# A change to a kernel

A Trainium2 kernel in raw Bass. Each change is traced through the code before it is run; then its result is given, and at the end why.

## The inputs

From the reference program:

~~~python
kernel_name = 'mk_seq_postln_d1_jaxref_r4_ab91af'
_drawn_inputs = setup_inputs
def setup_inputs(seed: int=0):
    np.random.seed(seed)
    _w = jnp.asarray
    def _L0_attn_setup():
        import jax, jax.numpy as jnp
        import numpy as np
        H, HKV, HD = (16, 4, 128)
        def _rope(x, cos, sin):
            xr = x.reshape(*x.shape[:-1], HD // 2, 2)
            a, b = (xr[..., 0], xr[..., 1])
            c = cos[None, :, None, :]
            s = sin[None, :, None, :]
            return jnp.stack([a * c - b * s, a * s + b * c], axis=-1).reshape(x.shape)
        key = jax.random.key(seed)
        ks = jax.random.split(key, 5)
        B, T, C = (2, 512, 512)
        std = 0.02
        return {'x': jax.random.normal(ks[0], (B, T, C), jnp.float32), 'Wq': jax.random.normal(ks[1], (C, H * HD), jnp.float32) * std, 'bq': jnp.zeros((H * HD,), jnp.float32), 'Wk': jax.random.normal(ks[2], (C, HKV * HD), jnp.float32) * std, 'bk': jnp.zeros((HKV * HD,), jnp.float32), 'Wv': jax.random.normal(ks[3], (C, HKV * HD), jnp.float32) * std, 'bv': jnp.zeros((HKV * HD,), jnp.float32), 'Wo': jax.random.normal(ks[4], (H * HD, C), jnp.float32) * std, 'bo': jnp.zeros((C,), jnp.float32)}
    _L0_attn_in = _L0_attn_setup()
    def _L0_ffn_setup():
        import jax, jax.numpy as jnp
        import numpy as np
        TOP_K = 8
        CAPACITY = 256
        key = jax.random.key(seed)
        k1, k2, k3, k4 = jax.random.split(key, 4)
        B, S, H, E, I = (2, 256, 512, 64, 192)
        hidden_states = jax.random.normal(k1, (B, S, H), dtype=jnp.float32)
        router_weight = jax.random.normal(k2, (E, H), dtype=jnp.float32) * 0.02
        gate_up_proj = jax.random.normal(k3, (E, H, 2 * I), dtype=jnp.float32) * 0.02
        down_proj = jax.random.normal(k4, (E, I, H), dtype=jnp.float32) * 0.02
        return {'hidden_states': hidden_states, 'router_weight': router_weight, 'gate_up_proj': gate_up_proj, 'down_proj': down_proj}
    _L0_ffn_in = _L0_ffn_setup()
    _d = {'L0_attn_x': _L0_attn_in['x'], 'L0_attn_Wq': _L0_attn_in['Wq'], 'L0_attn_bq': _L0_attn_in['bq'], 'L0_attn_Wk': _L0_attn_in['Wk'], 'L0_attn_bk': _L0_attn_in['bk'], 'L0_attn_Wv': _L0_attn_in['Wv'], 'L0_attn_bv': _L0_attn_in['bv'], 'L0_attn_Wo': _L0_attn_in['Wo'], 'L0_attn_bo': _L0_attn_in['bo'], 'L0_ffn_router_weight': _L0_ffn_in['router_weight'], 'L0_ffn_gate_up_proj': _L0_ffn_in['gate_up_proj'], 'L0_ffn_down_proj': _L0_ffn_in['down_proj']}
    _x0 = _d['L0_attn_x']
    _d['L0_attn_x'] = jax.random.normal(jax.random.fold_in(jax.random.key(seed), 1), (1, 2048, 512), dtype=_x0.dtype)
    del _x0
    return _d
def setup_inputs(seed=0):
    import zlib
    import numpy as np
    out = dict(_drawn_inputs(seed))
    spreads = {'L0_attn_bq': (0.0, 0.8),
     'L0_attn_bk': (0.0, 0.8),
     'L0_attn_bv': (0.0, 0.1),
     'L0_attn_bo': (0.0, 0.1)}
    factors = {'L0_attn_Wq': 3.572,
     'L0_attn_Wk': 3.514,
     'L0_ffn_router_weight': 5.471,
     'L0_ffn_gate_up_proj': 4.936,
     'L0_ffn_down_proj': 4.934}
    for name, (base, spread) in spreads.items():
        noise = np.random.default_rng([zlib.crc32(name.encode()), seed]).standard_normal(out[name].shape)
        drawn = base * np.exp(spread * noise) if base else spread * noise
        out[name] = jnp.asarray(drawn.astype(out[name].dtype))
    for name, factor in factors.items():
        out[name] = (out[name] * factor).astype(out[name].dtype)
    return out
~~~

## The kernel

This version passes the check below. Parts that the changes do not touch are left out, as marked.

~~~python
from contextlib import ExitStack
from dataclasses import dataclass
from typing import Callable
import numpy as np
import concourse.bass as bass
from concourse import mybir
F32 = mybir.dt.float32
F32R = mybir.dt.float32r
BF16 = mybir.dt.bfloat16
I32 = mybir.dt.int32
U32 = mybir.dt.uint32
ALU = mybir.AluOpType
ACT = mybir.ActivationFunctionType
AX_X = mybir.AxisListType.X
P = 128
T = 2048
C = 512
H, HKV, HD = 16, 4, 128
G = H // HKV
E, TOPK, CAP = 64, 8, 256
I = 192
IT = I - P
NB = T // P
# ... lines 24 to 26 left out
MASKED = -1.0e30
HI, LO = 0, 1
SLOTS = E * CAP
CH = CAP // P
WO_EARLY = 12
def loop(eng, n, body):
    body(0, True)
    with eng.Fori(1, n) as i:
        body(i, False)
def wait_alone(eng, passed, sem, value):
    eng.wait_ge(sem, value)
    eng.sem_inc(passed, 1)
# ... lines 39 to 47 left out
class Place:
    def __init__(self, nc, prefix, base):
        self.nc, self.prefix, self.base, self.end = nc, prefix, base, 0
    def __call__(self, name, shape, dt=F32, kb=None):
        at = self.end if kb is None else int(kb * 1024)
# ... lines 53 to 57 left out
        self.end = at + -(-size // 32) * 32
        return self.nc.alloc_sbuf_tensor_at(self.prefix + name, shape, dt, offset=self.base + at)
def stage_project(nc, passed, x, wqk, wv, bv, cos, sin, ident_d, qk_d, v_d):
    NH = H + HKV
    with ExitStack() as ctx:
        def sb(name, shape, dt=F32):
            return ctx.enter_context(nc.sbuf_tensor("p1_" + name, shape, dt))
        def ps(name, shape):
            return ctx.enter_context(nc.psum_tensor("p1_" + name, shape, F32))
        def sem(name):
            return ctx.enter_context(nc.semaphore("p1_" + name))
# ... lines 69 to 92 left out
        ident_in, const_in, bv_in = sem("ident_in"), sem("const_in"), sem("bv_in")
# ... lines 94 to 106 left out
        def _(sp):
# ... lines 108 to 113 left out
            def load_x(tb, k):
                sp.wait_ge(xt_done, tb - 1)
                sp.dma_start(xraw[k][:], x[bass.ds(tb * P, P), :]).then_inc(x_in[k], 16)
            def store_v(tb, k):
                sp.wait_ge(v_lo, tb + 1)
                sp.dma_start(v_d[bass.ds(tb, 1)].rearrange("o j p h d -> p (o j) h d"),
# ... lines 120 to 124 left out
            sp.dma_start(cosT[:], cos).then_inc(const_in, 16)
            sp.dma_start(sinT[:], sin).then_inc(const_in, 16)
            with sp.Fori(2, NB // 2) as i:
# ... lines 128 to 132 left out
            def head_step(i, first, last=False):
                for k in range(2):
                    n = i * 2 + k
                    if not last:
                        sp.wait_ge(w_lo, n + 1)
                        sp.dma_start(w_raw[k][:], wqk[bass.ds(n + 2, 1)].rearrange("o p m -> (o p) m")
                                     ).then_inc(w_in[k], 16)
                    for t in range(NT):
                        sp.wait_ge(q_lo, n * NT + (t + 1))
                        sp.dma_start(qk_d[bass.ds(n, 1), :, t].rearrange("o p h t -> (o p) h t"),
                                     qout[k][:, t].bitcast(F32)).then_inc(q_out[k], 16)
            with sp.Fori(0, NH // 2 - 1) as i:
                head_step(i, False)
            head_step(NH // 2 - 1, False, last=True)
# ... lines 147 to 150 left out
        def _(pe):
            def transposes(tb, k, i, early):
                pe.wait_ge(x_in[k], i * 16 + 16)
                if not early:
                    pe.wait_ge(xt_lo, tb - 1)
                for c in range(NC):
                    last = nc.tensor.transpose(pt[k][:, c, :], xraw[k][:, c * P:(c + 1) * P], ident[:])
                last.then_inc(xt_done, 1)
            def project_v(tb, k, early):
                pe.wait_ge(xt_lo, tb + 1)
                if not early:
                    pe.wait_ge(v_full, tb - 1)
                for n, (a, b) in enumerate(split3(xt[k], wv_s)):
                    for c in range(NC):
                        last = nc.tensor.matmul(pv[k][:], a[:, c, :], b[:, c * C:(c + 1) * C],
                                                start=(n == 0 and c == 0), stop=(n == 2 and c == NC - 1))
                last.then_inc(v_mm, 1)
# ... lines 168 to 174 left out
            with pe.Fori(1, NB // 2 - 1) as i:
# ... lines 176 to 182 left out
            def head_step(i, first):
                for k in range(2):
                    n = i * 2 + k
                    pe.wait_ge(w_lo, n + 1)
                    for t in range(NT):
# ... lines 188 to 192 left out
                        for m, (a, b) in enumerate(split3(w_s[k], xT)):
                            for c in range(NC):
                                last = nc.tensor.matmul(pq[t][:], a[:, c * P:(c + 1) * P],
                                                        b[:, c, t * 512:(t + 1) * 512],
                                                        start=(m == 0 and c == 0), stop=(m == 2 and c == NC - 1))
                        last.then_inc(q_mm, 1)
            loop(pe, NH // 2, head_step)
        @block.scalar
        def _(act):
# ... lines 202 to 204 left out
            def x_hi(tb, k, early):
                act.wait_ge(xt_done, tb + 1)
                if not early:
# ... lines 208 to 211 left out
            def v_hi_part(tb, k, i, early):
                act.wait_ge(v_full, tb + 1)
                if not early:
# ... lines 215 to 222 left out
            with act.Fori(1, NB // 2 - 1) as i:
# ... lines 224 to 226 left out
            def weights_hi(n, k, i, early):
                act.wait_ge(w_in[k], i * 16 + 16)
                if not early:
                    act.wait_ge(q_mm, n * NT - NT)
                    act.wait_ge(q_swap, n * NT - NT)
                nc.scalar.copy(bias[k][:], w_raw[k][:, NC * P:])
                nc.scalar.copy(w_s[k][HI][:], w_raw[k][:, 0:NC * P]).then_inc(w_hi, 1)
            def swap(q, n, k, t, early):
                act.wait_ge(q_mm, q + 1)
                if not early:
# ... lines 237 to 243 left out
            def q_hi_part(q, k, t, i, early):
                act.wait_ge(q_rot, q + 1)
                if t == 0 and not early:
                    act.wait_ge(q_out[k], i * (16 * NT))
                nc.scalar.copy(qout[k][:, t, HI, :], qr[t][:]).then_inc(q_hi, 1)
            weights_hi(0, 0, 0, True)
            for k in range(2):
                v_hi_part(NB - 2 + k, k, NB // 2 - 1, False)
            def head_step(i, first, last=False):
                for k in range(2):
                    n = i * 2 + k
                    for t in range(NT):
# ... lines 256 to 259 left out
                        elif k > 0:
                            q_hi_part(q - 2, 0, t + NT - 2, i, first)
                        elif not first:
                            q_hi_part(q - 2, 1, t + NT - 2, i, False)
                        if t == 0 and not (last and k == 1):
                            weights_hi(n + 1, 1 - k, i + k, first and k == 0)
            head_step(0, True)
            with act.Fori(1, NH // 2 - 1) as i:
                head_step(i, False)
            head_step(NH // 2 - 1, False, last=True)
# ... lines 270 to 272 left out
        def _(dve):
# ... lines 274 to 282 left out
            def keep_lo(tb, k):
                dve.wait_ge(xt_lo, tb + 1)
                nc.vector.tensor_copy(xT[LO][:, :, bass.ds(tb * P, P)], xt[k][LO][:].bitcast(F32)).then_inc(lo_kept, 1)
            def v_bias(tb, k, early):
                dve.wait_ge(v_mm, tb + 1)
                if not early:
                    dve.wait_ge(v_lo, tb - 1)
                nc.vector.tensor_tensor(vfull[k][:], pv[k][:], bv_b[:], ALU.add).then_inc(v_full, 1)
# ... lines 291 to 297 left out
            def step(i, first):
                for k in range(2):
                    tb = i * 2 + k
                    x_lo(tb + 2, k)
                    v_bias(tb, k, first)
                    keep_lo(tb + 2, k)
                    v_lo_part(tb, k)
            step(0, True)
            with dve.Fori(1, NB // 2 - 1) as i:
                step(i, False)
# ... lines 308 to 312 left out
            def rotate(q, n, head, t, first):
# ... lines 314 to 317 left out
                nc.vector.scalar_tensor_tensor(rc[k][:], pq[t][:], bias_v[head][:], cosT[:, cols], ALU.add, ALU.mult)
                nc.vector.tensor_tensor(rs[k][:], sw[k][:], sinT[:, cols], ALU.mult).then_inc(q_prod, 1)
            def join(q, t, first):
# ... lines 321 to 323 left out
                wait_alone(dve, passed, q_prod, q + 1)
                nc.vector.tensor_tensor(qr[t][:], rc[k][:], rs[k][:], ALU.add).then_inc(q_rot, 1)
# ... lines 326 to 333 left out
            dve.wait_ge(const_in, 32)
            def head_step(i, first, last=False):
                for k in range(2):
                    n = i * 2 + k
                    for t in range(NT):
# ... lines 339 to 341 left out
                        elif k > 0:
                            q_lo_part(n * NT + (t - 2), 0, t + NT - 2)
                        elif not first:
                            q_lo_part(n * NT + (t - 2), 1, t + NT - 2)
                        join(n * NT + t, t, first and k == 0)
                        if t == 0 and not (last and k == 1):
                            weights_lo(n + 1, 1 - k)
            head_step(0, True)
            with dve.Fori(1, NH // 2 - 1) as i:
                head_step(i, False)
            head_step(NH // 2 - 1, False, last=True)
# ... lines 353 to 355 left out
        def _(pool):
            def keep_hi(i, first):
                for k in range(2):
                    wait_alone(pool, passed, xt_hi, i * 2 + (k + 1))
                    nc.gpsimd.tensor_copy(xT[HI][:, :, bass.ds((i * 2 + k) * P, P)], xt[k][HI][:].bitcast(F32)
                                          ).then_inc(hi_kept, 1)
            loop(pool, NB // 2, keep_hi)
def stage_attend(nc, passed, ident_d, mask_d, qk_d, v_d, o_d, wo, wo_raw, wo_in):
# ... lines 364 to 380 left out
    before, last_use = {}, {}
# ... lines 382 to 386 left out
    with ExitStack() as ctx:
        def sb(name, shape, dt=F32):
            return ctx.enter_context(nc.sbuf_tensor("p2_" + name, shape, dt))
        def ps(name, shape):
            return ctx.enter_context(nc.psum_tensor("p2_" + name, shape, F32))
        def sem(name):
            return ctx.enter_context(nc.semaphore("p2_" + name))
# ... lines 394 to 411 left out
        S = ps("S", [P, 2, 1024])
        TP = [ps(f"TP{k}", [P, 4, P]) for k in range(2)]
        O = [ps(f"O{k}", [P, 2, P]) for k in range(2)]
        const_in, const_ready = sem("const_in"), sem("const_ready")
# ... lines 416 to 421 left out
        den_ready, inv_ready, normed = sem("den_ready"), sem("inv_ready"), sem("normed")
# ... lines 423 to 427 left out
        def load_q(sp, j, tc):
            sp.dma_start(q[tc % 2][:].bitcast(F32), qk_d[bass.ds(j * G, G), :, tc]
                         .rearrange("g p h t -> p g h t")).then_inc(q_in[tc % 2], 16)
        def load_next(sp, j):
            sp.dma_start(k_next[:].bitcast(F32), qk_d[bass.ds(j + H, 1), :, 0].rearrange("o p h t -> (o p) h t")
                         ).then_inc(next_in, 16)
            sp.dma_start(v_next[:].bitcast(F32), v_d[0:4, bass.ds(j, 1)].rearrange("b o p h d -> (o p) b h d")
                         ).then_inc(next_in, 16)
        def load_k(sp, j, c):
            sp.dma_start(kT[:, c].bitcast(F32), qk_d[bass.ds(j + H, 1), :, c].rearrange("o p h t -> (o p) h t")
                         ).then_inc(k_in[c], 16)
        def load_v(sp, j, c):
            sp.dma_start(v[:, c * 4:(c + 1) * 4, :, :].bitcast(F32), v_d[c * 4:(c + 1) * 4, bass.ds(j, 1)]
# ... lines 441 to 444 left out
        def steps(eng, step, tail):
            def body(j, first):
                for i in range(U):
                    step(j, i, first)
            loop(eng, HKV, body)
            for i in range(U, U + tail + 1):
                step(HKV - 1, i, False)
        @block.sync
        def _(sp):
            sp.dma_start(ident[:], ident_d).then_inc(const_in, 16)
            sp.dma_start(maskf[:], mask_d).then_inc(const_in, 16)
# ... lines 456 to 458 left out
            def store(j, p):
                b, g = blk(2 * p), 2 * p % G
                sp.wait_ge(o_lo, j * PAIRS + (p + 1 + FREE))
                sp.dma_start(o_d[b, :, bass.ds(j, 1), g:g + 2].rearrange("p o g h t -> p (o g) h t"),
                             oT[p % 2][:].bitcast(F32)).then_inc(o_out[p % 2], 16)
            def head(j, first=False, last=False):
# ... lines 465 to 473 left out
                for p in range(PAIRS - 2):
# ... lines 475 to 479 left out
                    if p == 5 and not last:
# ... lines 481 to 483 left out
                    if p in (6, 14, 22):
# ... lines 485 to 488 left out
                        elif not last:
                            load_q(sp, j + 1, 0)
            head(0, first=True)
            with sp.Fori(1, HKV - 1) as j:
                head(j)
            sp.dma_start(wo_raw[:], wo[:, 0:WO_EARLY, :]).then_inc(wo_in, 16)
            head(HKV - 1, last=True)
# ... lines 496 to 500 left out
        def _(pe):
            def scores(j, u, a, first):
# ... lines 503 to 505 left out
                elif u % 16 == 0 and a == 0:
# ... lines 507 to 524 left out
            def turn(j, back, u, t):
                if t % 2 == 0:
                    pe.wait_ge(normed, j * SG[U] + (SG[u] + t // 2 + 1 - back * SG[U]))
# ... lines 528 to 532 left out
            def weigh(j, back, p, part, half=None):
# ... lines 534 to 537 left out
                if part == 0 and half != 1:
                    if p == 0:
                        pe.wait_ge(v_first, j + 1)
                    elif p % 8 == 0:
# ... lines 542 to 544 left out
                for s in range(mid, hi) if half == 1 else range(lo, mid):
                    for n, (x, y) in enumerate(split3([v[:, s, h, :] for h in (HI, LO)],
# ... lines 547 to 551 left out
                        elif p == PAIRS - 1 and s == cut - 1 and n == 2:
                            mm.then_inc(v_free, 1)
            def step(j, i, first):
                at = lagged(i, LAG, first)
                turns = [(j, at[1], at[0], t) for t in range(ntr(at[0]))] if at and i < U + LAG else []
                at = lagged(i, WEIGH, first)
                halves = [None]
                if len(turns) > 2 and (i >= U or ngrp(i) == 1):
                    halves = [0, 1]
                if i < U and len(halves) == 1:
                    scores(j, i, 0, first)
                if len(halves) == 2:
                    weigh(j, at[1], at[0] // 2, at[0] % 2, 0)
                for args in turns[0:2]:
                    turn(*args)
                if i < U and len(halves) == 2:
                    scores(j, i, 0, first)
                if i < U and ngrp(i) == 2:
                    scores(j, i, 1, first)
                if at and i < U + WEIGH:
                    weigh(j, at[1], at[0] // 2, at[0] % 2, halves[-1])
                for args in turns[2:]:
                    turn(*args)
            pe.wait_ge(const_ready, 2)
            steps(pe, step, WEIGH - 1)
        @block.scalar
        def _(act):
            act.wait_ge(const_in, 32)
# ... lines 580 to 603 left out
            def step(j, i, first):
                at = lagged(i, OUT, first)
                if at and i % 2 == OUT % 2:
                    out_hi(j, at[1], at[0] // 2, first)
                at = lagged(i, LAG, first)
                turns = [(j, at[1], at[0], t) for t in range(ntr(at[0]))] if at and i < U + LAG else []
                for a in range(2):
                    for args in turns[2 * a:2 * a + 2]:
                        p_hi(*args)
                    if i < U and a < ngrp(i):
                        exp(j, i, a)
            steps(act, step, OUT - 2)
        @block.vector
        def _(dve):
# ... lines 618 to 626 left out
            def row_max(j, u, a):
# ... lines 628 to 631 left out
                r = nc.vector.reduce_max(out[:, k:k + 1], S[:, score_group(u, a), 0:w], AX_X, negate=True)
# ... lines 633 to 637 left out
            def recip(j, back, u):
# ... lines 639 to 642 left out
                else:
                    nc.vector.scalar_tensor_tensor(den[:, k:k + 1], rsum[:, k, 0:1], part[:, k:k + 1], rsum[:, k, 1:2],
                                                   ALU.mult, ALU.add).then_inc(den_ready, 1)
# ... lines 646 to 658 left out
            def step(j, i, first):
                if i == 0:
                    take_k(j)
                if i == (0 if first else WEIGH - 1):
                    take_v(j, first)
                at = lagged(i, OUT, first)
                if at and i % 2 == OUT % 2:
                    out_lo(j, at[1], at[0] // 2)
                former, at = lagged(i, 1, first), lagged(i, LAG, first)
                turns = [(j, at[1], at[0], t) for t in range(ntr(at[0]))] if at and i < U + LAG else []
                if i < U:
                    row_max(j, i, 0)
                if former and i < U + 1:
                    recip(j, former[1], former[0])
                for args in turns[0:2]:
                    p_lo(*args)
                if i < U and ngrp(i) == 2:
                    row_max(j, i, 1)
                for args in turns[2:]:
                    p_lo(*args)
            steps(dve, step, OUT - 2)
        @block.gpsimd
        def _(pool):
            def step(j, first):
                for u in range(U):
                    k = u % KEEP
                    wait_alone(pool, passed, inv_ready, j * U + (u + 1))
                    for a in range(ngrp(u)):
                        cols = slice(a * 1024, min(width(u), a * 1024 + 1024))
                        scale = part[:, k:k + 1] if a < ngrp(u) - 1 else 1.0
                        nc.gpsimd.tensor_scalar(prob[k][:, cols], prob[k][:, cols], inv[:, k:k + 1], scale,
                                                ALU.mult, ALU.mult).then_inc(normed, 1)
            loop(pool, HKV, step)
def stage_route(nc, base, ident, sems, passed, x, wo, bo, rw, ident_d, lower_d, o_d, x1_d, sum_d, slot_d, wo_raw, wo_in):
    with ExitStack() as ctx:
        sb = Place(nc, "p3_", base)
        def ps(name, shape):
            return ctx.enter_context(nc.psum_tensor("p3_" + name, shape, F32))
        def sem(name):
            return sems.enter_context(nc.semaphore("p3_" + name))
        PARTS = 4
# ... lines 700 to 706 stand in the diff
        iota_e = sb("iota_e", [P, E])
        pair = [sb(f"pair{k}", [P, TOPK, 2]) for k in range(2)]
        zero = sb("zero", [P, C])
        xr = [sb(f"xr{k}", [P, C]) for k in range(2)]
        xb = [sb(f"xb{k}", [P, C]) for k in range(2)]
        h = [sb(f"h{k}", [P, C]) for k in range(2)]
        st = sb("st", [P, 6])
        mv = sb("mv", [P, 2])
        sd, rstd = sb("sd", [P, 1]), sb("rstd", [P, 1])
        x1 = [sb(f"x1{k}", [P, C]) for k in range(2)]
        x1T = sb("x1T", [P, NC, P])
# ... lines 718 to 724 stand in the diff
        pos = sb("pos", [P, TOPK])
        slot, over, wk = sb("slot", [P, TOPK]), sb("over", [P, TOPK]), sb("wk", [P, TOPK])
        slot_i = [sb(f"slot_i{k}", [P, TOPK], U32) for k in range(2)]
        assert sb.end <= 138 * 1024
        acc = [ps(f"acc{k}", [P, C]) for k in range(2)]
        xtp = ps("xtp", [P, NC, P])
        lg = ps("lg", [P, E])
        cum = ps("cum", [P, E])
        tot = ps("tot", [P, E])
        const_in, zeroed, ones_ready = sem("const_in"), sem("zeroed"), sem("ones_ready")
        blank_out, spare_out = sem("blank_out"), sem("spare_out")
        wo_last_in, wo_hi, wo_lo = sem("wo_last_in"), sem("wo_hi"), sem("wo_lo")
        ot_in = [[sem(f"ot_in{k}{s}") for s in range(2)] for k in range(2)]
        xr_in = [sem(f"xr_in{k}") for k in range(2)]
        biased, projected, normed = sem("biased"), sem("projected"), sem("normed")
        norm_step, choose_step, place_step = sem("norm_step"), sem("choose_step"), sem("place_step")
        var_ready, sd_ready = sem("var_ready"), sem("sd_ready")
        x1_out = [sem(f"x1_out{k}") for k in range(2)]
        sum_out = [sem(f"sum_out{k}") for k in range(2)]
# ... lines 744 to 750 stand in the diff
            for s in range(2):
                sp.dma_start(ot[k][:, s * H // 2:(s + 1) * H // 2].bitcast(F32),
                             o_d[bass.ds(b, 1), :, s * HKV // 2:(s + 1) * HKV // 2]
                             .rearrange("o p j g h t -> (o p) (j g) h t")).then_inc(ot_in[k][s], 16)
            sp.dma_start(xr[k][:], x[bass.ds(b * P, P), :]).then_inc(xr_in[k], 16)
        def sync(sp, load_weights):
            load_block(sp, 0, 0)
            sp.dma_start(wo_last[:], wo[:, WO_EARLY:, :]).then_inc(wo_last_in, 16)
            sp.dma_start(bo_b[:], bo.partition_broadcast(P)).then_inc(const_in, 16)
            sp.dma_start(ident[:], ident_d).then_inc(const_in, 16)
            sp.dma_start(rwT[:], rw).then_inc(const_in, 16)
            sp.dma_start(lower[:], lower_d[:, 0:P]).then_inc(const_in, 16)
            load_block(sp, 1, 1)
            sp.dma_start(slot_d.rearrange("(p s) o -> p (s o)", p=P), lower_d[:, P:]).then_inc(blank_out, 16)
            sp.wait_ge(zeroed, 1)
            for n in range(CH):
                rows = slice(T + n * P, T + (n + 1) * P)
                sp.dma_start(x1_d[rows, :], zero[:]).then_inc(spare_out, 16)
                for k in range(2):
                    sp.dma_start(sum_d[k][rows, :], zero[:]).then_inc(spare_out, 16)
            def step(i, last=False):
                for k in range(2):
                    b = i * 2 + k
                    if not last:
                        sp.wait_ge(projected, b + 1)
                        sp.wait_ge(biased, b + 1)
                        load_block(sp, b + 2, k)
                    sp.wait_ge(normed, b + 1)
                    sp.dma_start(x1_d[bass.ds(b * P, P), :], x1[k][:]).then_inc(x1_out[k], 16)
                    sp.dma_start(sum_d[0][bass.ds(b * P, P), :], x1[k][:]).then_inc(sum_out[k], 16)
                    sp.dma_start(sum_d[1][bass.ds(b * P, P), :], zero[:]).then_inc(spare_out, 16)
            with sp.Fori(0, 3) as i:
                step(i)
            sp.wait_ge(wo_lo, PARTS)
            load_weights(sp)
            with sp.Fori(3, NB // 2 - 1) as i:
                step(i)
            step(NB // 2 - 1, last=True)
            sp.wait_ge(spare_out, (3 * CH + NB) * 16)
            for k in range(2):
                sp.wait_ge(x1_out[k], 16 * (NB // 2))
                sp.wait_ge(sum_out[k], 16 * (NB // 2))
# ... lines 793 to 798 stand in the diff
                        pe.wait_ge(wo_lo, n // PART + 1)
                    for m, (a, w) in enumerate(split3([ot[k][:, n, s, :] for s in (HI, LO)],
                                                      [wo_s[s][:, n, :] for s in (HI, LO)])):
                        mm = nc.tensor.matmul(acc[k][:], a, w, start=(n == 0 and m == 0), stop=(n == H - 1 and m == 2))
                if n == H - 1:
                    mm.then_inc(projected, 1)
            def turn(b, k, early):
                pe.wait_ge(normed, b + 1)
# ... lines 807 to 812 stand in the diff
                    mm = nc.tensor.transpose(xtp[:, c, :], x1[k][:, c * P:(c + 1) * P], ident[:])
                mm.then_inc(turned, 1)
            def logits(b, early):
                pe.wait_ge(copied, b + 1)
                if not early:
                    pe.wait_ge(topped, b)
                for c in range(NC):
                    mm = nc.tensor.matmul(lg[:], x1T[:, c, :], rwT[:, c, :], start=(c == 0), stop=(c == NC - 1))
# ... lines 821 to 827 stand in the diff
                    b = i * 2 + k
# ... lines 829 to 846 stand in the diff
        def scalar(act, weights_hi):
            act.wait_ge(wo_in, 16)
            for n in range(PARTS):
                part = slice(n * H // PARTS, (n + 1) * H // PARTS)
                if n == PARTS - 1:
                    act.wait_ge(wo_last_in, 16)
                nc.scalar.copy(wo_s[HI][:, part, :], wo_part(n)).then_inc(wo_hi, 1)
            def step(i, first, last=False):
                for k in range(2):
# ... lines 856 to 869 stand in the diff
            for i in (NB // 2 - 2, NB // 2 - 1):
                step(i, False, last=True)
        def vector(dve, weights_lo):
            nc.vector.memset(zero[:], 0.0).then_inc(zeroed, 1)
            nc.vector.memset(ones[:], 1.0).then_inc(ones_ready, 1)
            nc.vector.memset(eps[:], EPS)
            nc.vector.memset(count[:], 0.0)
            for n in range(PARTS):
                part = slice(n * H // PARTS, (n + 1) * H // PARTS)
# ... lines 879 to 885 stand in the diff
                    at[0] += 1
                    assert at[0] <= links
                    ins.then_inc(done, 1)
                    wait_alone(dve, passed, done, b * links + at[0])
                return link
# ... lines 891 to 897 stand in the diff
                dve.wait_ge(sd_ready, b + 1)
                link(nc.vector.reciprocal(rstd[:], sd[:]))
                if not early:
                    dve.wait_ge(x1_out[k], i * 16)
# ... lines 902 to 907 stand in the diff
                link(nc.vector.max(top[:], lg[:]))
                link(nc.vector.max_index(topi[:], top[:], lg[:]))
                nc.vector.tensor_scalar(ntop[:], top[:, 0:1], -1.0, None, ALU.mult).then_inc(topped, 1)
# ... lines 911 to 917 stand in the diff
            def place(b, k, i, early):
                link = chain(place_step, 4, b)
                dve.wait_ge(summed, b + 1)
                link(nc.vector.tensor_tensor(posn[:], cum[:], count[:], ALU.add))
                nc.vector.tensor_tensor(count[:], tot[:], count[:], ALU.add)
                link(nc.vector.tensor_tensor(pick[:], hot[:], posn[:].unsqueeze(1).to_broadcast([P, TOPK, E]), ALU.mult))
                link(nc.vector.tensor_reduce(pos[:], pick[:], AX_X, ALU.add))
                nc.vector.tensor_scalar(over[:], pos[:], float(CAP), float(2 * SLOTS), ALU.is_ge, ALU.mult)
# ... lines 926 to 988 stand in the diff
    PARTS = 4
    with ExitStack() as ctx:
        sb = Place(nc, "p4_", base)
        def ps(name, shape):
            return ctx.enter_context(nc.psum_tensor("p4_" + name, shape, F32))
        def sem(name):
            return sems.enter_context(nc.semaphore("p4_" + name))
        WCOLS = NC * GU + C
        w_raw = [sb(f"w_raw{k}", [P, WCOLS], kb=183 + 8 * k) for k in range(2)]
        t_raw = sb("t_raw", [P, C])
        t_x = [sb(f"t_x{k}", [P, C], F32R) for k in range(2)]
        w_s = [[sb(f"w{k}{s}", [P, WCOLS], F32R, kb=138 + 16 * k + 8 * (s == "l")) for s in "hl"] for k in range(2)]
        xg = [[sb(f"xg{k}{c}", [P, C]) for c in range(CH)] for k in range(2)]
        table = sb("table", [P, P, 2])
        columns = [sb(f"columns{n}", [P, P]) for n in range(2)]
        tokT = sb("tokT", [P, E, CH], U32)
        gateT = sb("gateT", [P, E, CH])
        assert sb.end <= 183 * 1024
        xT = [sb(f"xT{s}", [P, NC, CAP], F32R, kb=1 + 4 * (s == "l")) for s in "hl"]
        sg, sgt = sb("sg", [P, CAP]), sb("sgt", [P, CAP])
        h = [sb(f"h{k}", [P, 2, CAP]) for k in range(2)]
        h_s = [[sb(f"h{k}{s}", [P, 2, CAP], F32R) for s in "hl"] for k in range(2)]
        y = [[sb(f"y{k}{c}", [P, C]) for c in range(CH)] for k in range(2)]
        assert sb.end <= 33 * 1024
# ... lines 1013 to 1015 left out
        py = [ps(f"py{c}", [P, C]) for c in range(CH)]
# ... lines 1017 to 1050 left out
        def sync(sp):
            sp.dma_start(table[:], slot_d.rearrange("(p s) o -> p s o", p=P)).then_inc(table_in, 16)
# ... lines 1053 to 1141 left out
        def weights_hi(act, b):
            if b in (NB - 4, NB - 3):
                gate_up_hi(act, b - (NB - 4))
            if b == NB - 2:
                down_hi(act, 0)
                down_hi(act, 1)
                rests_hi(act, 0)
# ... lines 1149 to 1280 left out
        def gpsimd(pool):
            def gather(e):
# ... lines 1283 to 1285 left out
                for c in range(CH):
                    nc.gpsimd.indirect_dma_start(
                        out=xg[k][c][:], out_offset=None, in_=x1_d,
                        in_offset=bass.IndirectOffsetOnAxis(ap=tokT[:, e, c:c + 1], axis=0)).then_inc(x_in[k][c], 16)
            def add_rows(e):
# ... lines 1291 to 1295 left out
                for c in range(CH):
                    nc.gpsimd.indirect_dma_start(
                        out=sum_d[k], out_offset=bass.IndirectOffsetOnAxis(ap=tokT[:, e, c:c + 1], axis=0),
                        in_=y[k][c][:], in_offset=None, compute_op=ALU.add).then_inc(added[k], 16)
# ... lines 1300 to 1308 left out
    return Programs(sync, tensor, scalar, vector, gpsimd), load_weights, weights_hi, weights_lo
def mixture(nc, base, passed, x, wo, bo, rw, ident_d, lower_d, o_d, x1_d, sum_d, slot_d, wo_raw, wo_in, gu, dn, even, even_in):
    with ExitStack() as sems:
        ident = Place(nc, "p34_", base)("ident", [P, P])
        route = stage_route(nc, base, ident, sems, passed, x, wo, bo, rw, ident_d, lower_d, o_d, x1_d, sum_d, slot_d, wo_raw, wo_in)
        experts, load_weights, weights_hi, weights_lo = stage_experts(
            nc, base, ident, sems, passed, gu, dn, slot_d, x1_d, sum_d, even, even_in)
# ... lines 1316 to 1325 left out
        def _(act):
            route.scalar(act, weights_hi)
# ... lines 1328 to 1336 left out
def stage_finish(nc, base, sum_d, out, even, even_in):
    GROUP = 4
    PARTS = 4
    with ExitStack() as ctx:
        sb = Place(nc, "p5_", base)
        def sem(name):
            return ctx.enter_context(nc.semaphore("p5_" + name))
# ... lines 1344 to 1369 left out
        def _(dve):
            nc.vector.memset(eps[:], EPS).then_inc(var_ready, 1)
            dve.wait_ge(even_in, 16 * (NB // PARTS))
            def statistics(g):
                for b in range(g * GROUP, (g + 1) * GROUP):
                    if b % PARTS == 0:
                        dve.wait_ge(odd_in[b // PARTS], 16)
                    nc.vector.tensor_tensor(total[:, b, :], even[:, b, :], odd[:, b, :], ALU.add).then_inc(joined, 1)
# ... lines 1378 to 1412 left out
def build(nc, x, wqk, wv, bv, cos, sin, ident, mask, lower, wo, bo, rw, gu, dn, out):
    qk_d = nc.dram_tensor("qk_scratch", [H + HKV, HD, NT, 2, 512], F32, kind="Internal").ap()
# ... lines 1415 to 1418 left out
    slot_d = nc.dram_tensor("slot_scratch", [SLOTS, 2], F32, kind="Internal").ap()
    with ExitStack() as ctx:
        passed = ctx.enter_context(nc.semaphore("passed"))
        stage_project(nc, passed, x, wqk, wv, bv, cos, sin, ident, qk_d, v_d)
        base = -(-nc.sbuf_base // 32) * 32
        wo_raw = Place(nc, "", base)("wo_raw", [P, WO_EARLY, C], kb=183)
        even = Place(nc, "", base)("even", [P, NB, C], kb=33)
        with nc.semaphore("wo_in") as wo_in, nc.semaphore("even_in") as even_in:
            stage_attend(nc, passed, ident, mask, qk_d, v_d, o_d, wo, wo_raw, wo_in)
            mixture(nc, base, passed, x, wo, bo, rw, ident, lower, o_d, x1_d, sum_d, slot_d, wo_raw, wo_in, gu, dn, even, even_in)
            stage_finish(nc, base, sum_d, out, even, even_in)
def constants():
    theta = (1.0 / 10000.0 ** (np.arange(0, HD, 2, dtype=np.float32) / np.float32(HD))).astype(np.float32)
    freqs = (np.arange(T, dtype=np.float32)[:, None] * theta[None, :]).astype(np.float32)
    root = np.float32((1.0 / np.sqrt(H)) ** 0.5)
# ... lines 1434 to 1437 left out
    mask = np.where(col <= row, 0.0, MASKED).astype(np.float32)
    lower = (row < col).astype(np.float32)
    blank = np.zeros((P, SLOTS // P, 2), np.float32)
    blank[:, :, 0] = T + np.arange(SLOTS).reshape(P, SLOTS // P) % CAP
    lower = np.concatenate([lower, blank.reshape(P, -1)], 1)
    return {"cos": cos, "sin": sin, "ident": np.eye(P, dtype=np.float32), "mask": mask, "lower": lower}
def layout(a):
    x, Wq, bq, Wk, bk, Wv, bv, Wo, bo, rw, gu, dn = a
    wq = Wq.reshape(NC, P, G, HKV, HD // 2, 2).transpose(3, 2, 1, 0, 5, 4).reshape(H, P, NC * HD)
    wk = Wk.reshape(NC, P, HKV, HD // 2, 2).transpose(2, 1, 0, 4, 3).reshape(HKV, P, NC * HD)
    bqh = bq.reshape(G, HKV, HD // 2, 2).transpose(1, 0, 3, 2).reshape(H, HD)
    bkh = bk.reshape(HKV, HD // 2, 2).transpose(0, 2, 1).reshape(HKV, HD)
    wo = Wo.reshape(G, HKV, HD, C).transpose(2, 1, 0, 3).reshape(HD, H, C)
# ... lines 1451 to 1461 left out
_ORDER = ["x", "wqk", "wv", "bv", "cos", "sin", "ident", "mask", "lower", "wo", "bo", "rw", "gu", "dn"]
# ... lines 1463 to 1478 left out
~~~

## The check

Each version is built for the chip and then run in the instruction-level simulator with its race detector on. The run must end, and the outputs must be finite and agree with the reference within bounds. A version can fail by a data race, a semaphore race, a deadlock, NaN or inf, wrong values, a read of memory that it has not written, or a refusal by the build. The simulator fills memory that was never written with NaN and refuses most reads of bytes that still belong to an earlier tile. The race detector takes semaphore waits and drains, with what follows from them, as order. Queue order serves between TensorE's matmuls and transposes, except in the row-tile case below; on another engine it does not order a compute instruction's write after an earlier compute instruction's read, whatever the distance. It also counts as data races, when nothing orders them, two engines on one PSUM bank and 32-partition quadrant, reads included; two matmuls from different row tiles of one tiling mode into one bank and quadrant; and two Pool instructions in which different Q7 cores both read or both write the same 16 partitions, the cores being counted from each operand's start partition. A wait on an engine's compute instruction covers its earlier compute instructions. Most reads of SBUF or PSUM bytes last written under another tensor's name are refused, padding included.

## Change 1, to the kernel above

~~~diff
--- before.py
+++ after.py
@@ -700,7 +700,7 @@
         ot = [sb(f"ot{k}", [P, H, 2, P], F32R, kb=1 + 16 * k) for k in range(2)]
         wo_s = [sb(f"wo{s}", [P, H, C], F32R) for s in "hl"]
         wo_last = sb("wo_last", [P, H - WO_EARLY, C])
-        lower, ones = sb("lower", [P, P]), sb("ones", [P, P])
+        lower, lower_b, ones = sb("lower", [P, P]), sb("lower_b", [P, P], BF16), sb("ones", [P, P], BF16)
         bo_b = sb("bo_b", [P, C])
         rwT = sb("rwT", [P, NC, E])
         eps = sb("eps", [P, 1])
@@ -718,7 +718,7 @@
         top, topi, topf = sb("top", [P, TOPK]), sb("topi", [P, TOPK], U32), sb("topf", [P, TOPK])
         ntop, et, esum, einv = sb("ntop", [P, 1]), sb("et", [P, TOPK]), sb("esum", [P, 1]), sb("einv", [P, 1])
         hot = sb("hot", [P, TOPK, E])
-        mask = sb("mask", [P, E])
+        mask = sb("mask", [P, E], BF16)
         count = sb("count", [P, E])
         posn = sb("posn", [P, E])
         pick = sb("pick", [P, TOPK, E])
@@ -744,7 +744,7 @@
         turned, copied, routed, topped, exped = sem("turned"), sem("copied"), sem("routed"), sem("topped"), sem("exped")
         masked, summed, placed = sem("masked"), sem("summed"), sem("placed")
         scattered = [sem(f"scattered{k}") for k in range(2)]
-        iota_ready, tok_next = sem("iota_ready"), sem("tok_next")
+        iota_ready, lower_ready = sem("iota_ready"), sem("lower_ready")
         def wo_part(n):
             return wo_raw[:, n * H // PARTS:(n + 1) * H // PARTS, :] if n < PARTS - 1 else wo_last[:]
         def load_block(sp, b, k):
@@ -793,6 +793,7 @@
                 sp.wait_ge(scattered[k], NB // 2 * (16 * TOPK))
         def tensor(pe):
             PART = H // PARTS
+            TURN, ROUTE, SUM = 7, 9, 14
             def project(b, k, heads, first):
                 for n in heads:
                     if first and n % PART == 0:
@@ -807,6 +808,7 @@
                 if early:
                     pe.wait_ge(const_in, 64)
                     pe.wait_ge(ones_ready, 1)
+                    pe.wait_ge(lower_ready, 1)
                 if not early:
                     pe.wait_ge(copied, b)
                 for c in range(NC):
@@ -821,7 +823,7 @@
                 mm.then_inc(routed, 1)
             def sums(b):
                 pe.wait_ge(masked, b + 1)
-                nc.tensor.matmul(cum[:], lower[:], mask[:], start=True, stop=True)
+                nc.tensor.matmul(cum[:], lower_b[:], mask[:], start=True, stop=True)
                 nc.tensor.matmul(tot[:], ones[:], mask[:], start=True, stop=True).then_inc(summed, 1)
             def step(i, first):
                 for k in range(2):
@@ -829,18 +831,20 @@
                     pe.wait_ge(ot_in[k][0], i * 16 + 16)
                     if not first:
                         pe.wait_ge(normed, b - 1)
-                    project(b, k, range(H // 2), first and k == 0)
-                    if not first:
-                        sums(b - 2)
-                    if not (first and k == 0):
+                    after = not (first and k == 0)
+                    project(b, k, range(TURN), not after)
+                    if after:
                         turn(b - 1, 1 - k, first)
+                    project(b, k, range(TURN, H // 2), not after)
                     pe.wait_ge(ot_in[k][1], i * 16 + 16)
-                    project(b, k, range(H // 2, 3 * H // 4), first and k == 0)
-                    if not (first and k == 0):
+                    project(b, k, range(H // 2, ROUTE), not after)
+                    if after:
                         logits(b - 1, first)
-                    project(b, k, range(3 * H // 4, H), first and k == 0)
+                    project(b, k, range(ROUTE, SUM), not after)
+                    if after:
+                        sums(b - 1)
+                    project(b, k, range(SUM, H), not after)
             loop(pe, NB // 2, step)
-            sums(NB - 2)
             turn(NB - 1, 1, False)
             logits(NB - 1, False)
             sums(NB - 1)
@@ -856,14 +860,14 @@
                     b = i * 2 + k
                     act.wait_ge(var_ready, b + 1)
                     nc.scalar.activation(sd[:], mv[:, 1:2], ACT.Sqrt, bias=eps[:]).then_inc(sd_ready, 1)
+                    if last:
+                        weights_hi(act, b)
                     act.wait_ge(turned, b + 1)
                     if not (first and k == 0):
                         act.wait_ge(routed, b)
                     nc.scalar.copy(x1T[:], xtp[:]).then_inc(copied, 1)
                     act.wait_ge(topped, b + 1)
                     nc.scalar.activation(et[:], top[:], ACT.Exp, bias=ntop[:], accum_out=esum[:]).then_inc(exped, 1)
-                    if last:
-                        weights_hi(act, i * 2 + k)
             step(0, True)
             with act.Fori(1, NB // 2 - 2) as i:
                 step(i, False)
@@ -879,7 +883,9 @@
                 dve.wait_ge(wo_hi, n + 1)
                 nc.vector.tensor_tensor(wo_s[LO][:, part, :], wo_part(n), wo_s[HI][:, part, :].bitcast(F32),
                                         ALU.subtract).then_inc(wo_lo, 1)
-            dve.wait_ge(iota_ready, 1)
+            dve.wait_ge(iota_ready, 3)
+            dve.wait_ge(const_in, 64)
+            nc.vector.tensor_copy(lower_b[:], lower[:]).then_inc(lower_ready, 1)
             def chain(done, links, b):
                 at = [0]
                 def link(ins):
@@ -891,7 +897,6 @@
             def normalise(b, k, i, early):
                 link = chain(norm_step, 3, b)
                 dve.wait_ge(projected, b + 1)
-                dve.wait_ge(biased, b + 1)
                 link(nc.vector.tensor_tensor(h[k][:], acc[k][:], xb[k][:], ALU.add))
                 link(nc.vector.bn_stats(st[:], h[k][:]))
                 nc.vector.bn_aggr(mv[:], st[:]).then_inc(var_ready, 1)
@@ -902,6 +907,9 @@
                     dve.wait_ge(sum_out[k], i * 16)
                 nc.vector.tensor_scalar(x1[k][:], h[k][:], mv[:, 0:1], rstd[:], ALU.subtract, ALU.mult
                                         ).then_inc(normed, 1)
+            def residual(b, k, n):
+                dve.wait_ge(xr_in[k], n * 16 + 16)
+                nc.vector.tensor_tensor(xb[k][:], xr[k][:], bo_b[:], ALU.add).then_inc(biased, 1)
             def choose(b):
                 link = chain(choose_step, 6, b)
                 wait_alone(dve, passed, routed, b + 1)
@@ -911,7 +919,9 @@
                 link(nc.vector.tensor_copy(topf[:], topi[:]))
                 link(nc.vector.tensor_tensor(hot[:], iota_e[:].unsqueeze(1).to_broadcast([P, TOPK, E]),
                                              topf[:].unsqueeze(2).to_broadcast([P, TOPK, E]), ALU.is_equal))
-                nc.vector.tensor_reduce(mask[:], hot[:].rearrange("p k e -> p e k"), AX_X, ALU.add).then_inc(masked, 1)
+                with nc.allow_low_precision(reason="each sum is zero or one"):
+                    nc.vector.tensor_reduce(mask[:], hot[:].rearrange("p k e -> p e k"), AX_X, ALU.add
+                                            ).then_inc(masked, 1)
                 dve.wait_ge(exped, b + 1)
                 link(nc.vector.reciprocal(einv[:], esum[:]))
                 link(nc.vector.tensor_scalar(wk[:], et[:], einv[:], None, ALU.mult))
@@ -926,63 +936,41 @@
                 link(nc.vector.scalar_tensor_tensor(slot[:], topf[:], float(CAP), pos[:], ALU.mult, ALU.add))
                 if not early:
                     dve.wait_ge(scattered[k], i * (16 * TOPK))
+                    nc.vector.tensor_scalar(pair[k][:, :, 0], pair[k][:, :, 0], float(2 * P), None, ALU.add)
                 nc.vector.tensor_copy(pair[k][:, :, 1], wk[:])
                 nc.vector.tensor_tensor(slot_i[k][:], slot[:], over[:], ALU.add).then_inc(placed, 1)
-            def step(i, first, second=False, last=False):
+            def step(i, first, last=False, end=False):
                 for k in range(2):
                     b = i * 2 + k
                     normalise(b, k, i, first)
-                    if k == 1:
-                        place(b - 1, 0, i, first)
-                    elif not first:
-                        place(b - 1, 1, i - 1, second)
-                    choose(b)
+                    if not (end and k == 1):
+                        residual(b + 1, 1 - k, i + k)
                     if last:
                         weights_lo(dve, b)
+                    choose(b)
+                    place(b, k, i, first)
+            residual(0, 0, 0)
             step(0, True)
-            step(1, False, second=True)
-            with dve.Fori(2, NB // 2 - 2) as i:
+            with dve.Fori(1, NB // 2 - 2) as i:
                 step(i, False)
-            for i in (NB // 2 - 2, NB // 2 - 1):
-                step(i, False, last=True)
-            place(NB - 1, 1, NB // 2 - 1, False)
+            step(NB // 2 - 2, False, last=True)
+            step(NB // 2 - 1, False, last=True, end=True)
         def gpsimd(pool):
-            nc.gpsimd.iota(iota_e[:], [[1, E]], base=0, channel_multiplier=0, allow_small_or_imprecise_dtypes=True)
+            nc.gpsimd.iota(iota_e[:], [[1, E]], base=0, channel_multiplier=0, allow_small_or_imprecise_dtypes=True
+                           ).then_inc(iota_ready, 1)
             for k in range(2):
                 nc.gpsimd.iota(pair[k][:, :, 0], [[0, TOPK]], base=k * P, channel_multiplier=1,
                                allow_small_or_imprecise_dtypes=True).then_inc(iota_ready, 1)
-            pool.wait_ge(const_in, 64)
-            def residual(b, k, i, early):
-                pool.wait_ge(xr_in[k], i * 16 + 16)
-                if not early:
-                    pool.wait_ge(normed, b - 1)
-                nc.gpsimd.tensor_tensor(xb[k][:], xr[k][:], bo_b[:], ALU.add).then_inc(biased, 1)
-            def scatter(b, k, i, early):
-                if not early:
-                    wait_alone(pool, passed, scattered[k], i * (16 * TOPK))
-                    nc.gpsimd.tensor_scalar(pair[k][:, :, 0], pair[k][:, :, 0], float(2 * P), None, ALU.add
-                                            ).then_inc(tok_next, 1)
-                    pool.wait_ge(tok_next, b - 1)
-                wait_alone(pool, passed, placed, b + 1)
-                for n in range(TOPK):
-                    nc.gpsimd.indirect_dma_start(
-                        out=slot_d, out_offset=bass.IndirectOffsetOnAxis(ap=slot_i[k][:, n:n + 1], axis=0),
-                        in_=pair[k][:, n, :], in_offset=None, bounds_check=SLOTS - 1, oob_is_err=False
-                    ).then_inc(scattered[k], 16)
-            for k in range(2):
-                residual(k, k, 0, True)
-            pool.wait_ge(iota_ready, 2)
             pool.wait_ge(blank_out, 16)
-            def step(i, first, last=False):
+            def step(i, first):
                 for k in range(2):
-                    b = i * 2 + k
-                    if not last:
-                        residual(b + 2, k, i + 1, False)
-                    scatter(b, k, i, first)
-            step(0, True)
-            with pool.Fori(1, NB // 2 - 1) as i:
-                step(i, False)
-            step(NB // 2 - 1, False, last=True)
+                    wait_alone(pool, passed, placed, i * 2 + (k + 1))
+                    for n in range(TOPK):
+                        nc.gpsimd.indirect_dma_start(
+                            out=slot_d, out_offset=bass.IndirectOffsetOnAxis(ap=slot_i[k][:, n:n + 1], axis=0),
+                            in_=pair[k][:, n, :], in_offset=None, bounds_check=SLOTS - 1, oob_is_err=False
+                        ).then_inc(scattered[k], 16)
+            loop(pool, NB // 2, step)
     return Programs(sync, tensor, scalar, vector, gpsimd)
 def stage_experts(nc, base, ident, sems, passed, gu, dn, slot_d, x1_d, sum_d, even, even_in):
     GU = 3 * P
~~~

### Trace

1. The hunks, in order.
 - Allocations: `lower_b` (bf16) is new, `ones` and `mask` become bf16.
 - Semaphores: `tok_next` goes, `lower_ready` comes.
 - PE constants `TURN, ROUTE, SUM = 7, 9, 14`, and a `lower_ready` wait in the early `turn`.
 - `sums` reads `lower_b`.
 - PE `step`: turn, logits and sums of block b-1 all sit inside the projection of block b, and `sums(NB - 2)` after the loop goes.
 - ACT: `weights_hi` moves ahead of the `turned` wait.
 - DVE prologue: waits `iota_ready` 3 and `const_in` 64, then copies `lower_b`.
 - DVE `normalise`: the `biased` wait goes.
 - DVE gains `residual`, writing `xb`.
 - `choose`: low-precision permission around the mask reduce.
 - `place`: the pair increment moves in from Pool; `step` runs normalise, residual, choose, place for one block.
 - Pool: keeps only the iotas and scatters, without `residual` or its waits.

2. Space and operands. `lower_b` adds 256 bytes per partition, `ones` loses 256, `mask` loses 128. No growth. `lower_b`, `ones` and `mask` are all bf16 matmul operands into fp32 PSUM. `lower` is 0/1 by `(row < col)`, `ones` is 1, and `mask` counts distinct top-k choices, so 0 or 1. All are exact in bf16, sums reach 128 in fp32, and the reduce stands inside `allow_low_precision`. Closed.

3. Who writes the new operands first? `ones` is memset with `ones_ready`. `lower_b` is copied after `dve.wait_ge(const_in, 64)`, the total of the four constant DMAs (bo_b, ident, rwT, lower). PE waits `lower_ready` 1 in `turn(0, 1 - k, True)`, before `sums(0)`. Closed by that wait.

4. PE order against DVE. At b=0 nothing but the projection runs. At b=1: heads 0..6, turn(0), head 7, head 8, logits(0), heads 9..13, sums(0), heads 14 and 15. Does DVE `place(0)`, waiting `summed` 1, block something that PE needs first? PE block 1 needs `ot_in[1]`, loaded without a DVE wait. At b=2 it needs `normed` 1 and `ot_in[0]` for the second load. Sync issues that load after `projected` 1 and `biased` 1, both due before `place(0)`. Middle b=8: load_block(8) needs `projected` 7 and `biased` 7, and residual(6) ran in DVE block 5. At the end PE runs turn(15), logits(15), sums(15), and `place(15)` waits `summed` 16. The counts meet, with no cycle.

5. `mask`, `cum`, `tot`. `choose(b)` rewrites `mask` after `place(b-1)` waited `summed` b, so after `sums(b-1)` read it. `sums(b)` rewrites `cum` and `tot` after `masked` b+1, which follows DVE's `place(b-1)`. Could `lg`, `cum` and `tot` share a bank? Between `masked` and `summed` DVE touches only SBUF. `logits(b)` waits `copied` b+1, which follows `normed` b+1 and so `place(b-1)`. Even a shared bank is serial.

6. `pair` moved to DVE. Blocks 0 and 1 use the iotas, ordered by `iota_ready` 3. At i=1, DVE waits `scattered[k]` 128 (8 DMAs of 16), adds 256, and the scatter reads after `placed`. At i=7 the wait is 896 and Pool cannot have issued later scatters. The add writes column 0 and the copy writes column 1. `slot_i` is overwritten after the same wait. `blank_out` still precedes the scatters. Closed.

7. ACT and weights. `weights_hi(act, b)` and `weights_lo(dve, b)` now precede the `turned` wait and `choose(b)`. Sync issues `load_weights` after block 5, before these blocks. The inner waits are partly left out, but nothing printed makes them wait on `choose(b)`.

8. `residual` counts. In block b it writes `xb[1-k]` for b+1 after `xr_in[1-k]` reaches (i+k)*16+16. b=0 asks `xr_in[1]` 16; b=1 asks `xr_in[0]` 32; b=14 asks `xr_in[1]` 128; b=15 is skipped by `end and k == 1`. Its overwrite of `xb[1-k]` follows the read by normalise(b-1), which is a `link` with a completion wait. Closed.

9. Reading `xb` without `biased`. Is the write by residual(b+1) ordered before `tensor_tensor(h[k][:], acc[k][:], xb[k][:], ALU.add)` in normalise(b+1)? For b+1 from 1 to 15, `choose(b)` stands between, and its `link` waits on a later DVE instruction, which covers the residual. Those blocks are ordered.

10. Block 0 is different. `residual(0, 0, 0)` stands right before `step(0, True)`, whose first act is `normalise(0, 0, 0, True)`. The stream is: wait `xr_in[0]` 16, write `xb[0]` (+1 `biased`), wait `projected` 1, read `xb[0]`. No link stands between. Does `projected` 1 imply the residual by another path? Block 0's projection waits on `ot_in` and `wo_lo`. The last `wo_lo` increment is issued before the residual, and a wait on it covers earlier instructions, not later ones. PE's `lower_ready` wait comes only in block 1, and its source also precedes the residual. Sync waits `biased` 1 only after `projected` 1, after loads 0 and 1 went out unconditionally. No path leads from completion of the residual to the read.

11. Does the DVE queue serve as order? The Trainium skill's VectorE page says that the drain between DVE operations does not make a same-engine read-after-write safe, and asks for a semaphore. The detector takes queue order between TensorE's matmuls and transposes, except in the row-tile case. Here writer and reader are adjacent DVE compute instructions, with only a sequencer wait on an unrelated semaphore between. No wrong number needs to appear, but the pair stays unordered.

12. Weighing. Deadlock, dtype, space and the moved pair increment all close. The one open pair is the write and first read of `xb[0]`, present on every schedule: the removed `biased` wait was replaced by the choose links in every block but the first. The forecast is a reported data race on `xb0` at block 0. The remaining doubt is whether the detector counts this same-engine read after write.

Verdict before the run: it fails with a data race (chance of passing: 12 in 100).

### Result

The version failed with a data race.

~~~text
RaceCondition: Single-core race (core 0)
READ(p3_xb0_12011) without proper synchronization with prior op WRITE(p3_xb0_12011) which is DVE instruction #2108, but this READ is only synchronized with DVE instructions through #2106.
Prior Instruction I-18867 : DVE TensorTensor wait:S[p3_xr_in0]>=16 out=[dt.float32@p3_xb0_12011_set:[[512, 128], [1, 512]]] in=[dt.float32@p3_xr0_12009_set:[[512, 128], [1, 512]], dt.float32@p3_bo_b_12002_set:[[512, 128], [1, 512]]] op=AluOpType.add  update:S[p3_biased]++1
Current Instruction I-18869 : DVE TensorTensor wait:S[p3_projected]>=1 out=[dt.float32@p3_h0_12013_set:[[512, 128], [1, 512]]] in=[dt.float32@p3_acc0_set:[[512, 128], [1, 512]], dt.float32@p3_xb0_12011_set:[[512, 128], [1, 512]]] op=AluOpType.add  update:S[p3_norm_step]++1
~~~

## Trying a fix

Step 10 found this fault. DVE instruction #2108 is `residual(0, 0, 0)`, which writes `p3_xb0` after `p3_xr_in0` 16; the READ is the first add of `normalise(0, 0, 0, True)`, waiting only for `p3_projected` 1 and ordered through #2106.

~~~diff
--- before.py
+++ after.py
@@ -951,4 +951,5 @@
                     place(b, k, i, first)
             residual(0, 0, 0)
+            dve.wait_ge(biased, 1)
             step(0, True)
             with dve.Fori(1, NB // 2 - 2) as i:
~~~

The wait for `biased` 1 counts the completion of the first residual, its only increment so far, so block 0 reads `xb[0]` in order. It cannot deadlock, since that residual needs only a load issued without conditions. Blocks 1 to 15 keep their order through the links in `choose`, and the later `biased` increments follow this wait. No space or count changes. The remaining risk is a second fault that the first one hid, likely around the moved weight helpers. Chance of passing: 88 in 100.

The patched version passed the check.

The run confirms that the single wait closes the race and that no second fault was hidden behind it in the simulator; the patched version was not run on a chip. The patch cures the fault. It holds DVE once before block 0 and gives up no part of the change, as the loop still has no `biased` wait. The forecast's risk in the weight helpers was a guess at left-out lines, marked as likely.

## Why change 1 failed

The deciding rule is that DVE queue order does not make a read after a write safe. It is in the check's own terms and on the Trainium skill's VectorE page, which asks for a semaphore despite the drain. Before the change `residual` ran on Pool, and the removed line `dve.wait_ge(biased, b + 1)` protected the read.

On a chip the outcome is unclear (not run). If `xr_in[0]` lands late, `projected` may already be 1 and the two operations run back to back. The page measured stale scalars and tile tails, not a whole-tile read in the same order.

The trace in hindsight. Steps 9 and 10 decided the case and hold: the links in `choose(b)` confine the gap to block 0. The result settles the doubt left in step 12, since the detector does count this DVE read after write. Step 7 rested partly on left-out lines of `weights_hi` and `weights_lo`. The patched version, which differs from the failing one only by the wait, supports the closings on counts, the moved pair increment and deadlock in the simulator.

To carry over. When a producer moves onto its consumer's DVE queue and the semaphore wait between them is dropped, check the prologue trip separately. Links that order the steady blocks may not stand between the first write and the first read.
